# A change to a kernel

A Trainium2 kernel in raw Bass. Each change is traced through the code before it is run; then its result is given, and at the end why.

## The inputs

The reference program's inputs, by name, type and shape:

~~~text
x: float32 [3125, 256]
src: int32 [50000]
dst: int32 [50000]
edge_weight: float32 [50000]
node_vec1: float32 [3125, 1]
node_vec1_n2: float32 [3125, 1]
L0_gnn_weight: float32 [256, 256]
L0_gnn_bias: float32 [256]
L1_gnn_W1: float32 [256, 256]
L1_gnn_att_src1: float32 [4, 64]
L1_gnn_att_dst1: float32 [4, 64]
L1_gnn_b1: float32 [256]
L1_gnn_W2: float32 [256, 256]
L1_gnn_att_src2: float32 [1, 256]
L1_gnn_att_dst2: float32 [1, 256]
L1_gnn_b2: float32 [256]
L2_gnn_W_self: float32 [256, 256]
L2_gnn_W_neigh: float32 [256, 256]
L3_gnn_W: float32 [256, 256]
L3_gnn_att_src: float32 [4, 64]
L3_gnn_att_dst: float32 [4, 64]
L3_gnn_bias: float32 [256]
~~~

## The kernel

This version passes the check below. Parts that the changes do not touch are left out, as marked.

~~~python
import numpy as np
import concourse.bass as bass
from concourse import mybir
from contextlib import ExitStack
fp32 = mybir.dt.float32
bf16 = mybir.dt.bfloat16
i32 = mybir.dt.int32
u8 = mybir.dt.uint8
ALU = mybir.AluOpType
ACT = mybir.ActivationFunctionType
X = mybir.AxisListType.X
P = 128
# ... lines 13 to 18 left out
        self.engine, self.sem, self.n = engine, sem, 0
    def step(self, instruction):
        instruction.then_inc(self.sem, 1)
        self.n = self.n + 1
    def link(self, instruction):
        self.step(instruction)
        self.engine.wait_ge(self.sem, self.n)
def gnn_kernel(nc, a, out):
    N, F = a["x"].shape
    E = a["src"].shape[0]
    K2 = F // P
    NT = -(-N // P)
    LAST = N - (NT - 1) * P
    NP = NT * P
    QB = 4
    U = 8
    C = -(-(E + 1) // (P * U)) * U
    Q = C // QB
    EP = C * P
    CX = C + NT - 1
    CX = -(-CX // U) * U
    PAD = NP - 1
    H = a["L1_gnn_att_src1"].shape[0]
    CH = F // H
    AUX = 2 * H + 1
# ... lines 44 to 48 left out
    GROUP = 8
    RING = 7
    PIECE = GROUP * P
    PN = C // GROUP
# ... lines 53 to 56 left out
    one_hots = nc.dram_tensor("one_hots", (2, PN, P, PIECE), bf16, kind="Internal").ap()
    low_rows = nc.dram_tensor("low_rows", (2, EP), u8, kind="Internal").ap()
    top = ExitStack()
    names = [0]
    def sb(stack, name, shape, dt):
        names[0] += 1
        return stack.enter_context(nc.sbuf_tensor(f"{name}_{names[0]}", shape, dt))
    def banks(stack, name, n):
        names[0] += 1
        return [stack.enter_context(nc.psum_tensor(f"{name}_{names[0]}_{i}", [P, 512], fp32)) for i in range(n)]
    def sem(stack, name):
        names[0] += 1
        s = stack.enter_context(nc.semaphore(f"{name}_{names[0]}"))
        stack.callback(lambda: nc.sync.sem_clear(s))
        return s
    with top:
        ident = sb(top, "ident", [P, P], fp32)
        iota = sb(top, "iota", [P, P], fp32)
        part = sb(top, "part", [P, 1], fp32)
        ones = sb(top, "ones", [P, P], fp32)
        row0 = sb(top, "row0", [P, P], fp32)
        hot_hi = [sb(top, "hot_hi", [P, NT, C], u8)]
        gidx_d = sb(top, "gidx_d", [P, CX], fp32)
        gidx_s = sb(top, "gidx_s", [P, CX], fp32)
        local_d = sb(top, "local_d", [P, CX], fp32)
        local_s = sb(top, "local_s", [P, CX], fp32)
        w_s = sb(top, "w_s", [P, CX], fp32)
# ... lines 84 to 90 stand in the diff
        join_f = sb(top, "join_f", [H, C], fp32)
        join_b = sb(top, "join_b", [H, C], fp32)
        gate_f = sb(top, "gate_f", [H, C], fp32)
        gate_b = sb(top, "gate_b", [H, C], fp32)
        hot_begin = sb(top, "hot_begin", [P, NT - 1, P], bf16)
        edge_aux = sb(top, "edge_aux", [P, CX, AUX], fp32)
        def row_broadcast(vec, rows=P):
            return vec.partition_broadcast(rows)
        slot_done = [top.enter_context(nc.semaphore(f"slot_done{s}")) for s in range(U)]
        slots_used = [0]
        sort_done = top.enter_context(nc.semaphore("sort_done"))
        with ExitStack() as ph, nc.Block() as block:
            made = sem(ph, "made")
            @block.gpsimd
            def _(pool):
                pool.iota(iota[:, :], [[1, P]], 0, 0, allow_small_or_imprecise_dtypes=True).then_inc(made, 1)
# ... lines 107 to 115 left out
        with ExitStack() as ph:
# ... lines 117 to 119 left out
            rows_f = sb(ph, "rows_f", [Q, 2, QB * P], fp32)
            rows_w = sb(ph, "rows_w", [Q, QB * P], fp32)
            edge = sb(ph, "edge", [P, 2, C], fp32)
# ... lines 123 to 126 left out
            hi_rep = sb(ph, "hi_rep", [P, 2, C], fp32)
            next_first = sb(ph, "next_first", [Q, QB], fp32)
            chunk_first = sb(ph, "chunk_first", [H, C], fp32)
            chunk_last = sb(ph, "chunk_last", [H, C], fp32)
# ... lines 131 to 138 stand in the diff
            hot_hi.append(sb(ph, "hot_hi_d", [P, NT, C], u8))
            unsorted = sb(ph, "unsorted", [1, 1], i32)
            with ExitStack() as st, nc.Block() as block:
# ... lines 142 to 148 left out
                summed = sem(st, "summed")
                sv = sem(st, "dve_chain")
# ... lines 151 to 180 left out
                def _(pe):
                    pe.wait_ge(counted, 1)
                    nc.tensor.matmul(ps[0][0:1, 0:1], falls_row[:, :], ones[0:Q, 0:1], start=True, stop=True).then_inc(summed, 1)
            with ExitStack() as st, nc.Block() as block:
                KN = 14
                KP = EP // KN
                COLS = QB * P
# ... lines 188 to 190 left out
                own = sb(st, "own", [Q, COLS], fp32)
# ... lines 192 to 206 left out
                back = sem(st, "back")
                sv = sem(st, "dve_chain")
# ... lines 209 to 238 left out
                def _(dve):
                    with dve.If(dve.value_load(unsorted[0:1, 0:1], min_val=0, max_val=1)):
# ... lines 241 to 249 left out
                        for n in range(KN):
# ... lines 251 to 262 left out
                            dve.sem_inc(keys_used, 1)
# ... lines 264 to 266 left out
                        dve.sem_inc(ranked, 1)
                        dve.wait_ge(back, 16)
                        v.step(dve.tensor_copy(rows_i[:, 0, :], rec[:, :, 2]))
# ... lines 270 to 276 stand in the diff
                turned = sem(st, "turned")
                stored = sem(st, "stored")
# ... lines 279 to 286 stand in the diff
                    sp.dma_start(dst_padded.rearrange("(b q p) -> q b p", b=QB, p=P),
                                 rows_f[:, 1, :].rearrange("q (b p) -> q b p", p=P)).then_inc(stored, 16)
                    for w in range(2):
# ... lines 290 to 293 left out
                    with nc.allow_non_contiguous_dma(reason="one value per chunk"):
# ... lines 295 to 299 left out
                        for b in range(QB):
                            n = Q if b < QB - 1 else Q - 1
                            at = b * Q + 1
# ... lines 303 to 305 left out
                def _(dve):
# ... lines 307 to 319 left out
                    to = rows_f[:, 1, :].rearrange("q (b p) -> q b p", p=P)
# ... lines 321 to 338 left out
                    dve.sem_inc(counted, 1)
                    v.step(dve.tensor_copy(gidx_d[:, 0:C], edge[:, 0, :]))
                    v.step(dve.tensor_copy(record[:, :, 0], edge[:, 1, :]))
                    v.step(dve.tensor_copy(record[:, :, 1], edge_w[:, :]))
# ... lines 343 to 354 stand in the diff
                    d = rows_f[:, 1, :].rearrange("q (b p) -> q b p", p=P)
                    v.link(dve.tensor_tensor(rf[:, 0, :, 1:P], d[:, :, 1:P], d[:, :, 0:P - 1], ALU.is_equal))
                    v.step(dve.tensor_scalar(last_rows[:, :, 0:P - 1], rf[:, 0, :, 1:P], -1.0, 1.0, ALU.mult, ALU.add))
# ... lines 358 to 365 left out
                    dve.sem_inc(last_made, 1)
                    v.link(dve.tensor_tensor(join_f[:, 1:C], chunk_first[:, 1:C], chunk_last[:, 0:C - 1], ALU.is_equal))
                    v.link(dve.tensor_scalar(join_b[:, 0:C - 1], join_f[:, 1:C], -1.0, BIG, ALU.add, ALU.mult))
                    v.link(dve.tensor_copy(join_f[:, 1:C], join_b[:, 0:C - 1]))
                    v.link(dve.tensor_tensor(gate_f[:, :], chunk_first[:, :], chunk_last[:, :], ALU.is_equal))
# ... lines 371 to 376 stand in the diff
                def _(pe):
                    pe.wait_ge(cast, 2)
                    for n, rows in enumerate((rows_f[:, 0, :], rows_f[:, 1, :], rows_w[:, :])):
                        for b in range(QB):
                            last = nc.tensor.transpose(ps[n][:, b * Q:(b + 1) * Q], rows[:, b * P:(b + 1) * P], ident[0:Q, 0:Q])
                        last.then_inc(turned, 1)
# ... lines 383 to 388 stand in the diff
                    last.then_inc(turned, 1)
            with ExitStack() as st, nc.Block() as block:
                ps = banks(st, "place", 4)
                hot = sb(st, "hot", [P, NT, C], bf16)
                place = sb(st, "place", [P, NT, C], fp32)
                before = sb(st, "before", [P, P], bf16)
# ... lines 395 to 398 left out
                summed = sem(st, "summed")
                sv = sem(st, "dve_chain")
                placed = sem(st, "placed")
                @block.gpsimd
                def _(pool):
                    pool.memset(ones_b[:, :], 1.0).then_inc(const_made, 1)
                    pool.memset(before[:, :], -1.0).then_inc(const_made, 1)
                    pool.wait_ge(const_made, 2)
                    pool.affine_select(out=before[:, :], in_=before[:, :], compare_op=ALU.is_ge, fill=0.0, base=0,
                                       pattern=[[-1, P]], channel_multiplier=1).then_inc(const_made, 1)
# ... lines 409 to 435 left out
            with ExitStack() as st, nc.Block() as block:
# ... lines 437 to 440 left out
                hot = sb(st, "hot", [P, RING, PIECE], bf16)
# ... lines 442 to 482 left out
                def _(pool):
                    with pool.Fori(0, C // U) as i:
                        for s in range(U):
                            pool.wait_ge(staged, 2 * U * i + 2 * s + 2)
                            pool.nop(nofuse=True)
                            pool.indirect_dma_start(out=records, out_offset=bass.IndirectOffsetOnAxis(ap=i_slot[:, s:s + 1], axis=0),
                                                    in_=r_slot[:, s, :], in_offset=None).then_inc(slot_done[s], 16)
                    for s in range(U):
# ... lines 491 to 503 stand in the diff
                    sp.dma_start(rec_rows[:, :, :, :].rearrange("q b p k -> q b (p k)"),
                                 records.rearrange("(b q p) k -> q b (p k)", b=QB, p=P)).then_inc(back, 16)
                @block.tensor
                def _(pe):
                    pe.wait_ge(back, 16)
                    for k in range(3):
# ... lines 510 to 515 stand in the diff
                def _(dve):
                    v = Chain(dve, sv)
                    dve.wait_ge(turned, 1)
# ... lines 519 to 523 left out
                    v.link(dve.tensor_copy(hi_f[:, 0, :], hi_i[:, 0, :]))
                    dve.sem_inc(hi_made, 1)
                    v.step(dve.tensor_copy(tile_s[:, 0:C], hi_i[0:1, 0, :]))
# ... lines 527 to 559 stand in the diff
            hot_made = sem(st, "hot_made")
            turned = sem(st, "turned")
            taken = sem(st, "taken")
            @block.vector
            def _(dve):
                for n in range(0, NT - 1, 4):
                    u = n // 4 % 2
                    dve.tensor_tensor(hot[:, u, :, :], iota[:, :].unsqueeze(1).broadcast_to([P, 4, P]),
                                      local_d[:, C + n:C + n + 4].unsqueeze(2).broadcast_to([P, 4, P]), ALU.is_equal).then_inc(hot_made, 1)
                    if n >= 4:
                        dve.wait_ge(turned, n // 4)
                        dve.tensor_copy(hot_begin[:, n - 4:n, :].rearrange("p t e -> p (t e)"), ps[1 - u][:, :]).then_inc(taken, 1)
                dve.wait_ge(turned, (NT - 1) // 4)
                dve.tensor_copy(hot_begin[:, NT - 5:NT - 1, :].rearrange("p t e -> p (t e)"), ps[((NT - 1) // 4 - 1) % 2][:, :]).then_inc(taken, 1)
            @block.tensor
            def _(pe):
                for n in range(0, NT - 1, 4):
# ... lines 577 to 580 left out
                    for k in range(4):
                        last = nc.tensor.transpose(ps[u][:, k * P:(k + 1) * P], hot[:, u, k, :], ident[:, :])
# ... lines 583 to 585 left out
        alphas = sb(top, "alphas", [P, NT, 2 * H], fp32)
# ... lines 587 to 592 left out
            def _(dve):
                dve.memset(x_sb[:, NT - 1, :], 0.0).then_inc(zeroed, 1)
                dve.memset(norm[:, :], 0.0).then_inc(zeroed, 1)
            @block.sync
            def _(sp):
                sp.wait_ge(zeroed, 2)
                sp.dma_start(x_sb[:, 0:NT - 1, :], a["x"][0:(NT - 1) * P, :].rearrange("(t p) f -> p t f", p=P)).then_inc(loaded, 16)
                sp.dma_start(x_sb[0:LAST, NT - 1, :], a["x"][(NT - 1) * P:N, :]).then_inc(loaded, 16)
                with nc.allow_non_contiguous_dma(reason="one value per node"):
                    sp.dma_start(norm[:, 0:NT - 1], a["node_vec1"][0:(NT - 1) * P, :].rearrange("(t p) o -> p (t o)", p=P)).then_inc(loaded, 16)
                    sp.dma_start(norm[0:LAST, NT - 1:NT], a["node_vec1"][(NT - 1) * P:N, :]).then_inc(loaded, 16)
                sp.wait_ge(loaded, 64)
# ... lines 605 to 615 left out
                sv = sem(st, "dve_chain")
# ... lines 617 to 630 left out
                def _(act):
                    act.wait_ge(var_made, 1)
                    act.activation(dev[:, :], var[:, :], ACT.Sqrt).then_inc(dev_made, 1)
                    act.wait_ge(scale_made, 1)
                    for t in range(NT):
                        act.activation(f_all[:, t, :], x_sb[:, t, :], ACT.Relu, bias=shift[:, t:t + 1], scale=rstd[:, t:t + 1])
        def load_weights(parts, attention=None, nh=0):
# ... lines 638 to 641 left out
                sv = sem(st, "dve_chain")
                @block.sync
                def _(sp):
                    for n, w in enumerate(parts):
                        sp.dma_start(W_sb[:, :, n * F:(n + 1) * F], w.rearrange("(k p) f -> p k f", p=P)).then_inc(loaded, 16)
                    for n, vector in enumerate(attention or ()):
                        sp.dma_start(vec[:, n, :], row_broadcast(vector.rearrange("h c -> (h c)"))).then_inc(loaded, 16)
                    sp.wait_ge(loaded, 16 * (len(parts) + len(attention or ())))
# ... lines 650 to 659 left out
        def project(f_all, cols, put, n_puts, table, table_src, scale=None):
            with ExitStack() as st, nc.Block() as block:
# ... lines 662 to 664 left out
                turned = sem(st, "turned")
                f_ready = sem(st, "f_ready")
                product = sem(st, "product")
# ... lines 668 to 689 left out
                def _(dve):
                    for t in range(NT):
                        dve.wait_ge(turned, t + 1)
                        if t >= 2:
                            dve.wait_ge(product, t - 1)
                        dve.tensor_copy(f_t[:, t % 2, :], ps_t[t % 2][:, 0:F]).then_inc(f_ready, 1)
                @block.scalar
                def _(act):
                    for t in range(NT):
                        act.wait_ge(product, t + 1)
                        put(act, t, ps_h[t % 2], taken)
                if table is not None:
                    @block.sync
                    def _(sp):
                        step = 5
                        for t in range(0, NT, step):
                            sp.wait_ge(taken, n_puts * (t + step))
                            sp.dma_start(table[t * P:(t + step) * P, :].rearrange("(t p) f -> p t f", p=P),
                                         table_src[:, t:t + step, :]).then_inc(stored, 16)
                        sp.wait_ge(stored, 16 * (NT // step))
        def split(v, parts, rest, table):
            dve = v.engine
            v.link(dve.tensor_copy(parts[:, 0, :, :], table))
            v.link(dve.tensor_tensor(rest[:, 0, :, :], table, parts[:, 0, :, :], ALU.subtract))
# ... lines 714 to 836 stand in the diff
                ps = banks(st, "ps", 8)
                rows = sb(st, "rows", [Q, H * QB * P], fp32)
                run_f = sb(st, "run_f", [Q, H * QB * P], fp32)
# ... lines 840 to 843 left out
                turned = sem(st, "turned")
# ... lines 845 to 848 left out
                sv = sem(st, "dve_chain")
# ... lines 850 to 852 left out
                def _(pe):
                    for h in range(nh):
                        for b in range(QB):
                            last = nc.tensor.transpose(ps[h][0:Q, b * P:(b + 1) * P], at_src[:, b * Q:(b + 1) * Q, h], ident[:, :])
                    last.then_inc(turned, 1)
                    pe.wait_ge(ran, 1)
                    for n, (tile, p) in enumerate(((run_f, P - 1), (run_b, 0))):
                        for b in range(QB):
                            last = nc.tensor.transpose(ps[4 + n][0:nh, b * Q:(b + 1) * Q], rows_v(tile)[:, :, b, p], ident[0:Q, 0:Q])
# ... lines 862 to 874 left out
                def _(dve):
# ... lines 876 to 900 left out
                    dve.sem_inc(ran, 1)
                    dve.wait_ge(turned, 4)
                    for h in range(nh):
                        v.step(dve.tensor_copy(top_src[:, :, h], ps[h][:, 0:C]))
                    dve.wait_ge(sv, v.n)
# ... lines 906 to 910 left out
                    v.link(dve.scalar_tensor_tensor(s, s, NEG_SLOPE, s, ALU.mult, ALU.max))
                    v.link(dve.tensor_tensor(d, m, d, ALU.add))
                    v.link(dve.scalar_tensor_tensor(d, d, NEG_SLOPE, d, ALU.mult, ALU.max))
# ... lines 914 to 922 stand in the diff
                    act.wait_ge(ready, 1)
                    act.activation(edge_aux[:, 0:C, 0:nh], at_src[:, :, 0:nh], ACT.Exp).then_inc(exped, 1)
        def aggregate(acc, table, index, local, tiles, weight=None, nh=0, aux=None, n_aux=0):
            W = F + n_aux
            with ExitStack() as st, nc.Block() as block:
# ... lines 928 to 931 left out
                hot = sb(st, "hot", [P, U, P], fp32)
# ... lines 933 to 938 left out
                product = sem(st, "product")
# ... lines 940 to 945 left out
                def _(act):
                    with act.Fori(0, iters) as i:
                        for s in range(U):
                            act.wait_ge(row_used, U * i + s + 1)
                            act.activation(i_slot[:, s:s + 1], index[:, bass.ds(U * i + s, 1)], ACT.Copy).then_inc(staged, 1)
                            if nh:
                                act.wait_ge(product, U * i + s + 1)
                                act.activation(msg[:, s:s + 1, F:W], aux[:, bass.ds(U * i + s, 1), 0:n_aux], ACT.Copy).then_inc(aux_put, 1)
                @block.gpsimd
                def _(pool):
                    with pool.Fori(0, iters) as i:
                        for s in range(U):
                            pool.wait_ge(staged, U * i + s + 1)
                            pool.nop(nofuse=True)
                            pool.indirect_dma_start(out=rows[:, s, 0:F], out_offset=None, in_=table,
                                                    in_offset=bass.IndirectOffsetOnAxis(ap=i_slot[:, s:s + 1], axis=0)).then_inc(row_in[s], 16)
# ... lines 962 to 1023 left out
        def gat_combine(acc, nh, bias, finish, temps):
            ch = F // nh
            with ExitStack() as st, nc.Block() as block:
# ... lines 1027 to 1031 left out
                sv = sem(st, "dve_chain")
                finish_sem = sem(st, "finish")
                @block.sync
                def _(sp):
                    sp.dma_start(vec[:, :], row_broadcast(bias)).then_inc(loaded, 16)
                @block.scalar
                def _(act):
                    act.wait_ge(ready, 1)
                    act.activation(small[:, 0:2, :, :], small[:, 0:2, :, :], ACT.Exp).then_inc(exped, 1)
                    finish(None, act, None, None, finish_sem)
                @block.vector
                def _(dve):
# ... lines 1044 to 1072 left out
                    dve.wait_ge(sv, v.n)
# ... lines 1074 to 1076 left out
        def put_h(act, t, bank, taken, nh=0, scale=None):
            if scale is None:
                act.activation(h_sb[:, t, :], bank[:, 0:F], ACT.Copy).then_inc(taken, 1)
            else:
                act.activation(h_sb[:, t, :], bank[:, 0:F], ACT.Copy, scale=scale[:, t:t + 1]).then_inc(taken, 1)
            if nh:
                act.activation(alphas[:, t, 0:2 * nh], bank[:, F:F + 2 * nh], ACT.Copy).then_inc(taken, 1)
        def attention_layer(table, nh, temps_scope, bias, finish):
# ... lines 1085 to 1092 stand in the diff
            work = sb(temps_scope, "work", [P, NT, F], fp32)
            gat_combine(acc, nh, bias, finish, work)
        with ExitStack() as ls:
            load_weights([a["L0_gnn_weight"]])
# ... lines 1097 to 1102 left out
            with ExitStack() as st, nc.Block() as block:
                vec = sb(st, "vec", [P, F], fp32)
                loaded = sem(st, "loaded")
                sv = sem(st, "dve_chain")
                @block.sync
                def _(sp):
                    sp.dma_start(vec[:, :], row_broadcast(a["L0_gnn_bias"])).then_inc(loaded, 16)
                @block.vector
                def _(dve):
                    v = Chain(dve, sv)
                    dve.wait_ge(loaded, 16)
                    v.link(dve.tensor_tensor(acc[:, :, :], acc[:, :, :], vec[:, :].unsqueeze(1).broadcast_to([P, NT, F]), ALU.add))
                    v.link(dve.scalar_tensor_tensor(x_sb[:, :, :], acc[:, :, :], 0.0, x_sb[:, :, :], ALU.max, ALU.add))
# ... lines 1116 to 1158 left out
                    sv = sem(st, "dve_chain")
# ... lines 1160 to 1169 left out
                    def _(sp):
                        for t in range(0, NT, 5):
                            sp.wait_ge(kept, t + 5)
                            sp.dma_start(tables[3][t * P:(t + 5) * P, :].rearrange("(t p) f -> p t f", p=P), neigh[:, t:t + 5, :]).then_inc(stored, 16)
                        sp.wait_ge(stored, 16 * (NT // 5))
# ... lines 1175 to 1178 left out
                sv = sem(st, "dve_chain")
# ... lines 1180 to 1202 left out
            def _(sp):
                sp.dma_start(out[0:(NT - 1) * P, :].rearrange("(t p) f -> p t f", p=P), x_sb[:, 0:NT - 1, :]).then_inc(stored, 16)
                sp.dma_start(out[(NT - 1) * P:N, :], x_sb[0:LAST, NT - 1, :]).then_inc(stored, 16)
                sp.wait_ge(stored, 32)
# ... lines 1207 to 1222 left out
~~~

## The check

Each version is built for the chip and then run in the instruction-level simulator with its race detector on. The run must end, and the outputs must be finite and agree with the reference within bounds. A version can fail by a data race, a semaphore race, a deadlock, NaN or inf, wrong values, a read of memory that it has not written, or a refusal by the build. The simulator fills memory that was never written with NaN and refuses most reads of bytes that still belong to an earlier tile.

## Change 1, to the kernel above

~~~diff
--- before.py
+++ after.py
@@ -84,7 +84,7 @@
         tile_d = sb(top, "tile_d", [1, CX], i32)
         tile_s = sb(top, "tile_s", [1, CX], i32)
         begin_d = sb(top, "begin_d", [1, NT], i32)
-        begin_s = sb(top, "begin_s", [1, NT], i32)
+        hot_tile = sb(top, "hot_tile", [NT, CX], bf16)
         is_last = sb(top, "is_last", [P, C], fp32)
         reset_f = sb(top, "reset_f", [Q, H * QB * P], fp32)
         reset_b = sb(top, "reset_b", [Q, H * QB * P], fp32)
@@ -131,8 +131,14 @@
             tile_first = sb(ph, "tile_first", [Q, QB], fp32)
             last_rows = sb(ph, "last_rows", [Q, QB, P], fp32)
             counts = sb(ph, "counts", [P, 2, NT], fp32)
-            begins = sb(ph, "begins", [1, 2, NT], fp32)
-            begins_i = sb(ph, "begins_i", [1, 2, NT], i32)
+            begins = sb(ph, "begins", [P, 2, NT], fp32)
+            begins_i = sb(ph, "begins_i", [P, 2, NT], i32)
+            begin_i = sb(ph, "begin_i", [P, 2, NT], i32)
+            begin_f = sb(ph, "begin_f", [P, 2, NT], fp32)
+            within = sb(ph, "within", [P, 2, NT], fp32)
+            to_local = sb(ph, "to_local", [P, 2, NT - 1], fp32)
+            chunk_of_row = sb(ph, "chunk_of_row", [Q, QB], fp32)
+            begin_pick = sb(ph, "begin_pick", [Q, 2, QB, NT], fp32)
             record = sb(ph, "record", [P, C, 4], fp32)
             rank = sb(ph, "rank", [P, C], fp32)
             rank_i = sb(ph, "rank_i", [P, C], i32)
@@ -270,7 +276,7 @@
                         v.step(dve.tensor_copy(rows_i[:, 1, :], rec[:, :, 0]))
                         v.link(dve.tensor_copy(rows_w[:, :], rec[:, :, 1]))
             with ExitStack() as st, nc.Block() as block:
-                ps = banks(st, "edges", 5)
+                ps = banks(st, "edges", 6)
                 cleared = sem(st, "cleared")
                 loaded = sem(st, "loaded")
                 cast = sem(st, "cast")
@@ -279,8 +285,14 @@
                 looked = sem(st, "looked")
                 spread = sem(st, "spread")
                 last_made = sem(st, "last_made")
+                picks_made = sem(st, "picks_made")
+                picked = sem(st, "picked")
+                rows_known = sem(st, "rows_known")
                 sv = sem(st, "dve_chain")
                 counted = sem(st, "counted")
+                @block.gpsimd
+                def _(pool):
+                    pool.iota(chunk_of_row[:, :], [[Q, QB]], 0, 1, allow_small_or_imprecise_dtypes=True).then_inc(rows_known, 1)
                 @block.sync
                 def _(sp):
                     sp.wait_ge(cast, 2)
@@ -343,12 +355,31 @@
                     v.step(dve.tensor_copy(record[:, :, 2], edge[:, 0, :]))
                     dve.wait_ge(spread, 1)
                     for w in range(2):
-                        v.link(dve.tensor_tensor_scan(begins[:, w, :], ones[0:1, 0:NT], ps[3][0:1, w * NT:(w + 1) * NT], 0.0,
+                        v.link(dve.tensor_tensor_scan(begins[:, w, :], ones[:, 0:NT], ps[3][:, w * NT:(w + 1) * NT], 0.0,
                                                       ALU.mult, ALU.add))
                     v.link(dve.tensor_copy(begins_i[:, :, :], begins[:, :, :]))
-                    v.step(dve.tensor_scalar(begin_s[:, :], begins_i[:, 0, :], 7, None, ALU.logical_shift_right))
-                    v.step(dve.tensor_scalar(begin_d[:, :], begins_i[:, 1, :], 7, None, ALU.logical_shift_right))
+                    v.step(dve.tensor_scalar(begin_d[:, :], begins_i[0:1, 1, :], 7, None, ALU.logical_shift_right))
+                    v.link(dve.tensor_scalar(begin_i[:, :, :], begins_i[:, :, :], 7, None, ALU.logical_shift_right))
+                    v.step(dve.tensor_copy(begin_f[:, :, :], begin_i[:, :, :]))
+                    v.link(dve.tensor_scalar(begins_i[:, :, :], begins_i[:, :, :], P - 1, None, ALU.bitwise_and))
+                    v.link(dve.tensor_copy(within[:, :, :], begins_i[:, :, :]))
+                    v.link(dve.tensor_scalar(within[:, :, :], within[:, :, :], 0.0, -2.0 * NP, ALU.is_equal, ALU.mult))
+                    for w in range(2):
+                        v.step(dve.scalar_tensor_tensor(to_local[:, w, :], iota[:, 1:NT], -float(P), within[:, w, 0:NT - 1], ALU.mult, ALU.add))
+                    dve.wait_ge(rows_known, 1)
+                    for w in range(2):
+                        for b in range(QB):
+                            v.step(dve.tensor_scalar(begin_pick[:, w, b, :], begin_f[0:Q, w, :], chunk_of_row[:, b:b + 1], None, ALU.is_equal))
+                    dve.wait_ge(sv, v.n)
+                    dve.sem_inc(picks_made, 1)
+                    for col, empty in ((gidx_d, 0.0), (local_d, -1.0), (gidx_s, 0.0), (local_s, -1.0), (w_s, 0.0), (tile_d, 0), (tile_s, 0)):
+                        v.step(dve.memset(col[:, C:CX], empty))
+                    v.link(dve.memset(hot_tile[:, C:CX], 0.0))
+                    v.step(dve.tensor_copy(tile_d[:, C:C + NT - 1], iota[0:1, 1:NT]))
+                    v.step(dve.tensor_copy(tile_s[:, C:C + NT - 1], iota[0:1, 1:NT]))
+                    v.step(dve.tensor_scalar(hot_tile[:, C:C + NT - 1], iota[0:NT, 1:NT], part[0:NT, 0:1], None, ALU.is_equal))
                     v.link(dve.tensor_copy(hi_rep[:, 1, :], ps[4][:, 0:C]))
+                    v.step(dve.tensor_scalar(hot_tile[:, 0:C], hi_rep[0:NT, 1, :], part[0:NT, 0:1], None, ALU.is_equal))
                     v.step(dve.scalar_tensor_tensor(local_d[:, 0:C], hi_rep[:, 1, :], -float(P), edge[:, 1, :], ALU.mult, ALU.add))
                     rf = reset_f[:, :].rearrange("q (h r p) -> q h r p", h=H, p=P)
                     rb = reset_b[:, :].rearrange("q (h r p) -> q h r p", h=H, p=P)
@@ -371,6 +402,9 @@
                     v.link(dve.tensor_scalar(gate_b[:, :], gate_f[:, :], -1.0, BIG, ALU.add, ALU.mult))
                     v.link(dve.tensor_tensor(gate_f[:, :], gate_b[:, :], join_f[:, :], ALU.add))
                     v.link(dve.tensor_tensor(gate_b[:, :], gate_b[:, :], join_b[:, :], ALU.add))
+                    dve.wait_ge(picked, 1)
+                    v.step(dve.tensor_copy(gidx_d[:, C:C + NT - 1], ps[5][:, 0:NT - 1]))
+                    v.step(dve.tensor_tensor(local_d[:, C:C + NT - 1], ps[5][:, NT:2 * NT - 1], to_local[:, 1, :], ALU.add))
                     dve.wait_ge(turned, 4)
                     v.link(dve.tensor_copy(is_last[:, :], ps[0][:, 0:C]))
                 @block.tensor
@@ -383,6 +417,12 @@
                     pe.wait_ge(counted, 1)
                     nc.tensor.matmul(ps[3][:, 0:2 * NT], ones[:, :], counts[:, :, :].rearrange("p w t -> p (w t)"), start=True, stop=True)
                     nc.tensor.matmul(ps[4][:, 0:C], row0[:, :], hi_f[:, 1, :], start=True, stop=True).then_inc(spread, 1)
+                    pe.wait_ge(picks_made, 1)
+                    for k in range(2):
+                        for b in range(QB):
+                            last = nc.tensor.matmul(ps[5][:, k * NT:(k + 1) * NT], rows_f[:, k, b * P:(b + 1) * P], begin_pick[:, 1, b, :],
+                                                    start=(b == 0), stop=(b == QB - 1))
+                    last.then_inc(picked, 1)
                     pe.wait_ge(last_made, 1)
                     for b in range(QB):
                         last = nc.tensor.transpose(ps[0][:, b * Q:(b + 1) * Q], last_rows[:, b, :], ident[0:Q, 0:Q])
@@ -491,13 +531,13 @@
                         pool.wait_ge(slot_done[s], 16 * (C // U))
             slots_used[0] += C // U
             with ExitStack() as st, nc.Block() as block:
-                ps = banks(st, "back", 4)
+                ps = banks(st, "back", 5)
                 rec_rows = sb(st, "rec_rows", [Q, QB, P, 4], fp32)
-                near = sb(st, "near", [P, 2, NT], fp32)
                 back = sem(st, "back")
                 turned = sem(st, "turned")
                 hi_made = sem(st, "hi_made")
                 spread = sem(st, "spread")
+                picked = sem(st, "picked")
                 sv = sem(st, "dve_chain")
                 @block.sync
                 def _(sp):
@@ -510,6 +550,11 @@
                         for b in range(QB):
                             last = nc.tensor.transpose(ps[k][:, b * Q:(b + 1) * Q], rec_rows[:, b, :, k], ident[0:Q, 0:Q])
                     last.then_inc(turned, 1)
+                    for k in range(3):
+                        for b in range(QB):
+                            last = nc.tensor.matmul(ps[4][:, k * NT:(k + 1) * NT], rec_rows[:, b, :, k], begin_pick[:, 0, b, :],
+                                                    start=(b == 0), stop=(b == QB - 1))
+                    last.then_inc(picked, 1)
                     pe.wait_ge(hi_made, 1)
                     nc.tensor.matmul(ps[3][:, 0:C], row0[:, :], hi_f[:, 0, :], start=True, stop=True).then_inc(spread, 1)
                 @block.vector
@@ -527,33 +572,10 @@
                     dve.wait_ge(spread, 1)
                     v.link(dve.tensor_copy(hi_rep[:, 0, :], ps[3][:, 0:C]))
                     v.link(dve.scalar_tensor_tensor(local_s[:, 0:C], hi_rep[:, 0, :], -float(P), edge[:, 0, :], ALU.mult, ALU.add))
-                    for col in (gidx_d, gidx_s, w_s):
-                        v.step(dve.memset(col[:, C:CX], 0.0))
-                    for col in (local_d, local_s):
-                        v.step(dve.memset(col[:, C:CX], -1.0))
-                    for col in (tile_d, tile_s):
-                        v.step(dve.memset(col[:, C:CX], 0))
-                    dve.wait_ge(sv, v.n)
-                    for t in range(NT - 1):
-                        for begin, w, pairs in ((begin_d, 1, ((gidx_d, gidx_d), (local_d, edge[:, 1, :]))),
-                                                (begin_s, 0, ((gidx_s, gidx_s), (w_s, w_s), (local_s, edge[:, 0, :])))):
-                            c = dve.value_load(begin[0:1, t:t + 1], min_val=0, max_val=C - 1)
-                            for to, of in pairs:
-                                v.step(dve.tensor_copy(to[:, C + t:C + t + 1], of[:, bass.ds(c, 1)]))
-                            v.step(dve.tensor_copy(near[:, w, t:t + 1], hi_rep[:, w, bass.ds(c, 1)]))
-                        v.step(dve.memset(tile_d[:, C + t:C + t + 1], t + 1))
-                        v.step(dve.memset(tile_s[:, C + t:C + t + 1], t + 1))
-                    dve.wait_ge(sv, v.n)
-                    own = sb(st, "own", [P, NT - 1], fp32)
-                    off = sb(st, "off", [P, NT - 1], fp32)
-                    for t in range(NT - 1):
-                        v.step(dve.memset(off[:, t:t + 1], float(P * (t + 1))))
-                    dve.wait_ge(sv, v.n)
-                    for w, col in ((0, local_s), (1, local_d)):
-                        v.link(dve.tensor_scalar(own[:, :], near[:, w, 0:NT - 1], float(P), None, ALU.mult))
-                        v.link(dve.tensor_tensor(own[:, :], own[:, :], off[:, :], ALU.is_equal))
-                        v.link(dve.scalar_tensor_tensor(own[:, :], own[:, :], -2.0 * NP, off[:, :], ALU.mult, ALU.subtract))
-                        v.link(dve.tensor_tensor(col[:, C:C + NT - 1], col[:, C:C + NT - 1], own[:, :], ALU.add))
+                    dve.wait_ge(picked, 1)
+                    v.step(dve.tensor_copy(gidx_s[:, C:C + NT - 1], ps[4][:, 0:NT - 1]))
+                    v.step(dve.tensor_copy(w_s[:, C:C + NT - 1], ps[4][:, NT:2 * NT - 1]))
+                    v.link(dve.tensor_tensor(local_s[:, C:C + NT - 1], ps[4][:, 2 * NT:3 * NT - 1], to_local[:, 0, :], ALU.add))
         with ExitStack() as st, nc.Block() as block:
             ps = banks(st, "turn", 2)
             hot = sb(st, "hot", [P, 2, 4, P], fp32)
@@ -714,123 +736,144 @@
             v.link(dve.tensor_copy(parts[:, 1, :, :], rest[:, 0, :, :]))
             v.link(dve.tensor_tensor(rest[:, 1, :, :], rest[:, 0, :, :], parts[:, 1, :, :], ALU.subtract))
             v.link(dve.tensor_copy(parts[:, 2, :, :], rest[:, 1, :, :]))
-        def load_pieces(sp, which, hot, hot_in, product, per_piece):
-            with sp.Fori(0, PN // RING) as i:
+        def load_pieces(queue, which, hot, hot_in, product, per_piece):
+            with queue.Fori(0, PN // RING) as i:
                 for r in range(RING):
                     n = RING * i + r
-                    sp.wait_ge(product, per_piece * (n + 1))
-                    sp.dma_start(hot[:, r, :], one_hots[which, bass.ds(n, 1), :, :].rearrange("o p e -> p (o e)")).then_inc(hot_in[r], 16)
-        def look_up_src(nh, found):
+                    queue.wait_ge(product, per_piece * (n + 1))
+                    queue.dma_start(hot[:, r, :], one_hots[which, bass.ds(n, 1), :, :].rearrange("o p e -> p (o e)")).then_inc(hot_in[r], 16)
+        def for_begins(engine, body):
+            for t0 in range(0, NT - 1, 8):
+                n = min(8, NT - 1 - t0)
+                _, at = nc.values_load_multi_w_load_instructions(
+                    begin_d[0:1, t0:t0 + n], engines=(engine,), min_val=0, max_val=C - 1,
+                    skip_runtime_bounds_check_because="a place in the edge list, shifted")
+                for k in range(n):
+                    body(t0 + k, at[k])
+        def look_up(nh, at_src, at_dst):
             W = NT * nh
             G = 4 if nh > 1 else GROUP
             per_piece = GROUP // G
+            DEPTH = 4
+            KD = 3 * nh
             with ExitStack() as st, nc.Block() as block:
                 parts = sb(st, "parts", [P, 3, NT, nh], bf16)
                 rest = sb(st, "rest", [P, 2, NT, nh], fp32)
-                hot = sb(st, "hot", [P, RING, PIECE], bf16)
+                turned_parts = sb(st, "turned_parts", [NT, 3, nh, P], bf16)
+                turned_rest = sb(st, "turned_rest", [NT, 2, nh, P], fp32)
+                turned_al = sb(st, "turned_al", [NT, nh, P], fp32)
+                met = sb(st, "met", [P, CX, 3, nh], bf16)
+                hot_s = sb(st, "hot_s", [P, RING, PIECE], bf16)
+                hot_d = sb(st, "hot_d", [P, RING, PIECE], bf16)
                 picked = sb(st, "picked", [P, RING, G, nh, NT], fp32)
-                ps = banks(st, "ps", RING)
-                hot_in = [sem(st, f"hot_in{r}") for r in range(RING)]
-                product = sem(st, "product")
+                beyond = sb(st, "beyond", [P, NT - 1, nh], fp32)
+                ps_s = banks(st, "ps_s", DEPTH + 1)
+                ps_d = banks(st, "ps_d", 2)
+                ps_m = banks(st, "ps_m", 1)[0]
+                src_in = [sem(st, f"src_in{r}") for r in range(RING)]
+                dst_in = [sem(st, f"dst_in{r}") for r in range(RING)]
+                src_product = sem(st, "src_product")
+                dst_product = sem(st, "dst_product")
+                begin_product = sem(st, "begin_product")
+                turned = sem(st, "turned")
+                split_made = sem(st, "split_made")
+                tile_product = sem(st, "tile_product")
+                met_made = sem(st, "met_made")
                 masked = sem(st, "masked")
-                summed = sem(st, "summed")
+                src_summed = sem(st, "src_summed")
+                dst_summed = sem(st, "dst_summed")
                 sv = sem(st, "dve_chain")
+                def bank_d(r):
+                    return ps_d[r % 2][:, 0:GROUP * KD]
                 @block.sync
                 def _(sp):
-                    load_pieces(sp, 0, hot, hot_in, product, per_piece)
+                    load_pieces(sp, 0, hot_s, src_in, src_product, per_piece)
+                @block.scalar
+                def _(act):
+                    for n in range(KD):
+                        act.wait_ge(tile_product, n + 1)
+                        act.activation(met[:, :, n // nh, n % nh], ps_s[n % (DEPTH + 1)][:, 0:CX], ACT.Copy).then_inc(met_made, 1)
+                    load_pieces(act, 1, hot_d, dst_in, dst_product, 1)
                 @block.vector
                 def _(dve):
                     v = Chain(dve, sv)
                     v.link(dve.memset(picked[:, 0, 0, 0, :], 0.0))
-                    dve.sem_inc(product, RING * per_piece)
+                    dve.sem_inc(src_product, RING * per_piece)
+                    dve.sem_inc(dst_product, RING)
+                    dve.wait_ge(turned, 1)
+                    v.link(dve.tensor_copy(turned_al[:, :, :].rearrange("t h p -> t (h p)"), ps_m[0:NT, 0:nh * P]))
+                    split(v, turned_parts, turned_rest, turned_al[:, :, :])
+                    dve.sem_inc(split_made, 1)
                     split(v, parts, rest, alphas[:, :, 0:nh])
-                    dve.sem_inc(summed, RING)
+                    dve.sem_inc(split_made, 1)
+                    dve.sem_inc(src_summed, RING)
+                    dve.sem_inc(dst_summed, RING)
                     dve.sem_inc(masked, RING)
                     def add_up(k, at):
                         dve.wait_ge(masked, RING + k + 1)
-                        dve.tensor_reduce(found[:, bass.ds(k * G, G), 0:nh], picked[:, at, :, :, :], X, ALU.add).then_inc(summed, 1)
+                        dve.tensor_reduce(at_src[:, bass.ds(k * G, G), 0:nh], picked[:, at, :, :, :], X, ALU.add).then_inc(src_summed, 1)
                     with dve.Fori(0, PN // RING) as i:
                         for n in range(RING * per_piece):
                             k = RING * per_piece * i + n
                             at = n % RING
-                            dve.wait_ge(product, RING * per_piece + k + 1)
-                            dve.wait_ge(summed, k + 1)
+                            dve.wait_ge(src_product, RING * per_piece + k + 1)
+                            dve.wait_ge(src_summed, k + 1)
                             dve.tensor_tensor(
                                 picked[:, at, :, :, :].rearrange("p c h t -> p c t h"),
-                                ps[at][:, 0:G * W].rearrange("p (c t h) -> p c t h", c=G, h=nh),
+                                ps_s[n % (DEPTH + 1)][:, 0:G * W].rearrange("p (c t h) -> p c t h", c=G, h=nh),
                                 hot_hi[0][:, :, bass.ds(k * G, G)].rearrange("p t c -> p c t").unsqueeze(3).broadcast_to([P, G, NT, nh]),
                                 ALU.mult).then_inc(masked, 1)
+                            if n % per_piece == 0:
+                                r = n // per_piece
+                                m = RING * i + r
+                                dve.wait_ge(dst_product, RING + m + 1)
+                                dve.tensor_reduce(at_dst[:, bass.ds(m * GROUP, GROUP), 0:nh],
+                                                  bank_d(r).rearrange("p (c k h) -> p c h k", c=GROUP, k=3), X, ALU.add).then_inc(dst_summed, 1)
                             if n:
                                 add_up(k - 1, (n - 1) % RING)
                         add_up(k, at)
-                    dve.wait_ge(summed, RING + PN * per_piece)
+                    dve.wait_ge(begin_product, 1)
+                    v.link(dve.tensor_reduce(beyond[:, :, :], ps_m[:, 0:(NT - 1) * KD].rearrange("p (c k h) -> p c h k", k=3, h=nh), X, ALU.add))
+                    dve.wait_ge(dst_summed, RING + PN)
+                    for_begins(mybir.EngineType.DVE, lambda t, c: v.link(
+                        dve.tensor_tensor(at_dst[:, bass.ds(c, 1), 0:nh], at_dst[:, bass.ds(c, 1), 0:nh], beyond[:, t:t + 1, :], ALU.add)))
+                    dve.wait_ge(src_summed, RING + PN * per_piece)
                 @block.tensor
                 def _(pe):
-                    with pe.Fori(0, PN // RING) as i:
-                        for r in range(RING):
-                            pe.wait_ge(hot_in[r], 16 * i + 16)
-                            for j in range(per_piece):
-                                n = per_piece * r + j
-                                at = n % RING
-                                pe.wait_ge(masked, RING * per_piece * i + n + 1)
-                                for g in range(G):
-                                    for k in range(3):
-                                        last = nc.tensor.matmul(ps[at][:, g * W:(g + 1) * W], hot[:, r, (j * G + g) * P:(j * G + g + 1) * P],
-                                                                parts[:, k, :, :].rearrange("p t h -> p (t h)"), start=(k == 0), stop=(k == 2))
-                                last.then_inc(product, 1)
-        def look_up_dst(nh, found):
-            with ExitStack() as st, nc.Block() as block:
-                parts = sb(st, "parts", [P, 3, NT, nh], bf16)
-                rest = sb(st, "rest", [P, 2, NT, nh], fp32)
-                hot = sb(st, "hot", [P, RING, PIECE], bf16)
-                beyond = sb(st, "beyond", [P, NT - 1, nh], fp32)
-                ps = banks(st, "ps", RING + 1)
-                hot_in = [sem(st, f"hot_in{r}") for r in range(RING)]
-                product = sem(st, "product")
-                begin_product = sem(st, "begin_product")
-                summed = sem(st, "summed")
-                sv = sem(st, "dve_chain")
-                @block.sync
-                def _(sp):
-                    load_pieces(sp, 1, hot, hot_in, product, 1)
-                @block.vector
-                def _(dve):
-                    v = Chain(dve, sv)
-                    v.link(dve.memset(beyond[:, 0, :], 0.0))
-                    dve.sem_inc(product, RING)
-                    split(v, parts, rest, alphas[:, :, nh:2 * nh])
-                    dve.sem_inc(summed, RING)
-                    with dve.Fori(0, PN // RING) as i:
-                        for r in range(RING):
-                            n = RING * i + r
-                            dve.wait_ge(product, RING + n + 1)
-                            dve.tensor_reduce(found[:, bass.ds(n * GROUP, GROUP), 0:nh],
-                                              ps[r][:, 0:GROUP * 3 * nh].rearrange("p (c k h) -> p c h k", c=GROUP, k=3), X, ALU.add).then_inc(summed, 1)
-                    dve.wait_ge(begin_product, 1)
-                    v.link(dve.tensor_reduce(beyond[:, :, :], ps[RING][:, 0:(NT - 1) * 3 * nh].rearrange("p (c k h) -> p c h k", k=3, h=nh), X, ALU.add))
-                    dve.wait_ge(summed, RING + PN)
+                    for h in range(nh):
+                        last = nc.tensor.transpose(ps_m[0:NT, h * P:(h + 1) * P], alphas[:, :, nh + h], ident[:, :])
+                    last.then_inc(turned, 1)
+                    pe.wait_ge(split_made, 1)
+                    for n in range(KD):
+                        if n > DEPTH:
+                            pe.wait_ge(met_made, n - DEPTH)
+                        nc.tensor.matmul(ps_s[n % (DEPTH + 1)][:, 0:CX], turned_parts[:, n // nh, n % nh, :], hot_tile[:, :],
+                                         start=True, stop=True).then_inc(tile_product, 1)
+                    pe.wait_ge(met_made, KD)
+                    pe.wait_ge(split_made, 2)
                     for t in range(NT - 1):
-                        c = dve.value_load(begin_d[0:1, t:t + 1], min_val=0, max_val=C - 1)
-                        v.link(dve.tensor_tensor(found[:, bass.ds(c, 1), 0:nh], found[:, bass.ds(c, 1), 0:nh], beyond[:, t:t + 1, :], ALU.add))
-                @block.tensor
-                def _(pe):
-                    pe.wait_ge(summed, RING)
-                    for t in range(NT - 1):
-                        last = nc.tensor.matmul(ps[RING][:, t * 3 * nh:(t + 1) * 3 * nh], hot_begin[:, t, :],
-                                                parts[:, :, t + 1, :], start=True, stop=True)
+                        last = nc.tensor.matmul(ps_m[:, t * KD:(t + 1) * KD], hot_begin[:, t, :],
+                                                met[:, C + t, :, :].rearrange("p k h -> p (k h)"), start=True, stop=True)
                     last.then_inc(begin_product, 1)
                     with pe.Fori(0, PN // RING) as i:
                         for r in range(RING):
-                            n = RING * i + r
-                            _, at = nc.values_load_multi_w_load_instructions(
-                                tile_d[0:1, bass.ds(n * GROUP, GROUP)], engines=(mybir.EngineType.PE,), min_val=0, max_val=NT - 1,
-                                skip_runtime_bounds_check_because="a tile is a node's number shifted")
-                            pe.wait_ge(hot_in[r], 16 * i + 16)
-                            pe.wait_ge(summed, n + 1)
+                            m = RING * i + r
+                            pe.wait_ge(dst_in[r], 16 * i + 16)
+                            pe.wait_ge(dst_summed, m + RING)
                             for g in range(GROUP):
-                                last = nc.tensor.matmul(ps[r][:, g * 3 * nh:(g + 1) * 3 * nh], hot[:, r, g * P:(g + 1) * P],
-                                                        parts[:, :, bass.ds(at[g], 1), :].rearrange("p k o h -> p k (o h)"), start=True, stop=True)
-                            last.then_inc(product, 1)
+                                last = nc.tensor.matmul(bank_d(r)[:, g * KD:(g + 1) * KD], hot_d[:, r, g * P:(g + 1) * P],
+                                                        met[:, bass.ds(m * GROUP + g, 1), :, :].rearrange("p o k h -> p (o k h)"), start=True, stop=True)
+                            last.then_inc(dst_product, 1)
+                            pe.wait_ge(src_in[r], 16 * i + 16)
+                            for j in range(per_piece):
+                                n = per_piece * r + j
+                                at = n % (DEPTH + 1)
+                                pe.wait_ge(masked, RING * per_piece * i + n + 1 + RING - DEPTH)
+                                for g in range(G):
+                                    for k in range(3):
+                                        last = nc.tensor.matmul(ps_s[at][:, g * W:(g + 1) * W], hot_s[:, r, (j * G + g) * P:(j * G + g + 1) * P],
+                                                                parts[:, k, :, :].rearrange("p t h -> p (t h)"), start=(k == 0), stop=(k == 2))
+                                last.then_inc(src_product, 1)
         def edge_softmax(nh, at_src, at_dst):
             L = nh * QB * P
             with ExitStack() as st, nc.Block() as block:
@@ -914,9 +957,8 @@
                     v.link(dve.tensor_tensor(s, s, d, ALU.subtract))
                     dve.sem_inc(ready, 1)
                     dve.wait_ge(exped, 1)
-                    for t in range(NT - 1):
-                        c = dve.value_load(begin_d[0:1, t:t + 1], min_val=0, max_val=C - 1)
-                        v.step(dve.tensor_copy(edge_aux[:, C + t:C + t + 1, :], edge_aux[:, bass.ds(c, 1), :]))
+                    for_begins(mybir.EngineType.DVE, lambda t, c: v.step(
+                        dve.tensor_copy(edge_aux[:, C + t:C + t + 1, :], edge_aux[:, bass.ds(c, 1), :])))
                     dve.wait_ge(sv, v.n)
                 @block.scalar
                 def _(act):
@@ -1085,8 +1127,7 @@
             with ExitStack() as st:
                 at_src = sb(st, "at_src", [P, C, nh], fp32)
                 at_dst = sb(st, "at_dst", [P, C, nh], fp32)
-                look_up_src(nh, at_src)
-                look_up_dst(nh, at_dst)
+                look_up(nh, at_src, at_dst)
                 edge_softmax(nh, at_src, at_dst)
             acc = sb(temps_scope, "acc", [P, NT, F + 2 * nh + 1], fp32)
             aggregate(acc, table, gidx_d, local_d, tile_d, nh=nh, aux=edge_aux, n_aux=2 * nh + 1)
~~~

### Trace

1. Hunks in order.
   - `begin_s` goes and `hot_tile` [NT, CX] bf16 comes.
   - `begins` and `begins_i` grow to P partitions. New: `begin_i`, `begin_f`, `within`, `to_local`, `chunk_of_row`, `begin_pick`.
   - The "edges" block takes 6 banks, three semaphores and a Pool iota. Its DVE part computes picks, fills C:CX and builds `hot_tile`. Its PE part fills `ps[5]`.
   - The "back" block takes 5 banks. PE fills `ps[4]`, and the `value_load` copies go.
   - `look_up_src` and `look_up_dst` merge into `look_up`: 5+2+1 banks, two rings, `met`.
   - `edge_softmax` uses `for_begins`. `attention_layer` calls `look_up`.

2. Broadcast counts. `ps[3][:, 0:2 * NT]` comes from `ones[:, :]` as lhsT, so all 128 rows are written, and `spread` is attached to the later matmul on in-order PE. The scan over `ps[3][:, ...]` has SBUF data0 and a single PSUM input, which is legal. `begin_d` reads row 0 of `begins_i`. The following link on `begin_i` waits for both before `begins_i` is ANDED in place. `begin_f` reads only `begin_i`.

3. Does `within` equal the old `near` test? Old: the column is suppressed when chunk c's first edge is in tile t+1. With begin = 128c and a nonempty tile the two agree. With begin = 128c+5 the first edge is in tile <= t, and both keep the column. With an empty tile t+1 on a boundary, old local values are >=128 or otherwise unmatched, and new ones are shifted by -2NP. Neither matches iota. The rule is equivalent.

4. Picks. The iota gives `Q*b + q`, which is the chunk of row q in block b, as in `"(b q p) -> q b p"`. `begin_pick[:, w, b, :]` is one-hot over rows and blocks. Four matmuls accumulate per k with start at b=0. The k=1 start clears bits in the bank but not k=0's finished data, as the Trainium skill's PSUM page states. Columns 50 and 75 fit one bank for NT=25 (NT-1 divides by 4 and NT by 5, so 25 is the likely size).
   - k=0 is source to `gidx_d`; k=1 is destination to `local_d`.
   - In "back", record fields 0,1,2 are destination, weight, source. They go to `gidx_s`, `w_s`, `local_s`, as the old copies did.

5. Ordering of picks. `dve.wait_ge(rows_known, 1)` covers the Pool write. `dve.wait_ge(sv, v.n)` precedes `sem_inc(picks_made, 1)`. PE waits `picks_made`, then signals `picked`, then waits `last_made`. DVE makes `last_made` before it waits `picked`, so no cycle exists. The C:CX memsets are followed by the linked `hot_tile` memset, so the later column writes come after them. The final `is_last` link covers the two stepped writes. `begin_pick` lives in `ph` and reaches "back" through block ends.

6. `hot_tile`. Columns 0:C compare `hi_rep` row values with `part`. Columns C..C+NT-2 compare `iota` 1..NT-1, giving tile t+1, and the rest is 0. So every column is written. The matmul of `turned_parts` [NT,128] by `hot_tile` [NT,CX] gives `met[p,c]` as the bf16 part for node p of chunk c's tile. One term times 1.0 stays exact when ACT casts it. CX must be <=512: C<=504 in multiples of 56 follows from the rings and Q<=128. C=504 would give CX=528, so the margin depends on E. C=448 gives 472. The old use of `ps[4][:, 0:C]` bounds only C, so a small build risk stays.

7. `met` phase, nh=4, KD=12. n=5 reuses bank 0 and waits `met_made` 1; n=11 reuses bank 1 and waits 7, where n=6 was the last user. This holds. `met_made, KD` precedes reuse by the main loop. For nh=1, n runs 0..2 with no waits needed. `ps_m` holds nh*128 <= 512 columns; DVE's copy is finished before `split_made`, and PE writes it again only after that.

8. Main loop, nh=4, per_piece=2, 14 per trip. PE for global k waits masked >= k+1+7-4, so masks 0..k-4 are complete. k=5 bank 0: masks 0..1 done, user was 0. k=14 has n=0, bank 0; the last user is n=10, and the wait gives 0..10. k=15 needs 11 and has it; k=17 needs 13 and has it. k=18 takes bank 4, last used by 9. The bank jump is covered by DEPTH=4.

9. nh=1, per_piece=1, 7 per trip (if such a layer exists). n=5 is bank 0, n=6 bank 1, and k=7 takes bank 0 again. The masked wait gives only masks 0..3, so is mask 5 still reading? PE first waits `dst_summed, m + RING` = 14, which needs destination reductions 0..6. On DVE, reduction 6 stands after masks 5 and 6 in a strict FIFO. So mask 5 has finished. For k=8, bank 1, reduction 7 is needed, and `add_up(6)` before it waited on mask 6 explicitly. The k=7 case rests on DVE completion order rather than its own semaphore. That is the thinnest link, though the skill's FIFO statement supports it.

10. Destination banks. `bank_d(r)` puts r=6 and the next r=0 both in bank 0, but m waits for all m earlier reductions, so even one bank would do. Liveness: PE makes destination m, then source k=2m. DVE waits source k, masks, then reduces m. PE's source 2m needs only mask 2m-4, so nothing closes a cycle. Last trip: `add_up(k, at)` finishes, and the final waits are RING+PN and RING+PN*per_piece, which match the counts.

11. Rings. `load_pieces` waits product >= per_piece*(n+1) with RING*per_piece preset. Piece 7 waits for piece 0's matmuls in both rings. ACT starts loading only after `met`, which PE produces without `dst_in`. Presets come before PE's own increments, because PE's loop is gated by `masked` and `dst_summed`, which DVE raises later. Each semaphore then has one incrementing engine.

12. Tail. `ps_m` uses 24*12=288 columns. `met[:, C + t]` is tile t+1, the old `parts[:, :, t + 1, :]`. `beyond` is linked, and additions to possibly equal chunks c are linked one after another. `for_begins` covers t=0..7, 8..15, 16..23. The copies in `edge_softmax` write distinct columns and are followed by `wait_ge(sv, v.n)`. `begin_s` has no remaining printed reader.

13. Space. `look_up` adds one 14 KiB ring and about 11 KiB for `met` at nh=4. It is freed before `acc` and `work`. The total cannot be formed from the printed lines. PSUM is exactly 8 banks.

14. Weighing. No certain fault was found. Remaining risks are the bank reuse at k=7 with one head, CX over 512, and SBUF space. The riskiest new access is the PE write of `ps_s[at]` across the trip edge, closed by the `masked` wait for two pieces and by `pe.wait_ge(dst_summed, m + RING)` for one. The forecast is a pass, with a PSUM race as the leading alternative.

Verdict before the run: it passes the check (chance of passing: 75 in 100).

### Result

The version passed the check.

## Why change 1 passed

A near version failed with a data race:

~~~text
PsumBankConflict: PSUM bank conflict (core 0): DVE READ(ps_d_219_0) and the earlier PE WRITE(ps_d_219_0) both use PSUM bank 5, partitions 0-31, and nothing orders them: the earlier instruction is PE instruction #812 and engine DVE is only synchronized with PE instructions through #792.
Prior Instruction I-4739 :  PE Matmult out=[dt.float32@ps_d_219_0_set+180:[[512, 128], [1, 12]]] in=[dt.bfloat16@met_213_set:R[PE_tmp_4737][[4992, 128], [1, 12]], dt.bfloat16@hot_d_215_set+1920:[[7168, 128], [1, 128]]] start_tensor_calc=True stop_tensor_calc=True tile_size=(128, 128) tile_position=(0, 0)  update:S[dst_product_236]++1
[cut]
~~~

From that version to this one:

~~~diff
--- before.py
+++ after.py
@@ -785,5 +785,5 @@
                 sv = sem(st, "dve_chain")
                 def bank_d(r):
-                    return ps_d[r // 4][:, (r % 4) * GROUP * KD:(r % 4 + 1) * GROUP * KD]
+                    return ps_d[r % 2][:, 0:GROUP * KD]
                 @block.sync
                 def _(sp):
@@ -860,5 +860,5 @@
                             m = RING * i + r
                             pe.wait_ge(dst_in[r], 16 * i + 16)
-                            pe.wait_ge(dst_summed, m + 1)
+                            pe.wait_ge(dst_summed, m + RING)
                             for g in range(GROUP):
                                 last = nc.tensor.matmul(bank_d(r)[:, g * KD:(g + 1) * KD], hot_d[:, r, g * P:(g + 1) * P],
~~~

The easiest place to break was `ps_d`, where PE writes destination products and DVE reduces them. DVE presets `dst_summed` to RING = 7 and each reduction adds 1. `pe.wait_ge(dst_summed, m + RING)` therefore lets PE write group m only after reductions 0 to m-1 are complete. No `ps_d` read is outstanding then, whatever `bank_d` returns. DVE in turn waits `dst_product` RING + m + 1 before it reads.

The near version waited only `m + 1`: group 1 needed 2, already met by the preset. Its `bank_d` packed four groups of 96 columns into a bank. The message's PE write starts at column 180 = 96 + 7*12, which is group r=1, g=7 in `ps_d[0]`. The DVE read beside it was likely the reduction of group 0. Disjoint columns do not help. The PSUM skill page makes bank × quadrant the unit of collision, and the message reports the same bank, partitions 0-31.

The new wait decides the case. The `r % 2` layout with the old wait would still let group 2 meet the read of group 0 (not run). The old layout with the new wait would be ordered (not run).

The trace in hindsight. The forecast was right. Step 10 decided it: "m waits for all m earlier reductions, so even one bank would do". That is the near fault, closed by the correct line.

Step 13 is false in "about 11 KiB for `met`": the message's partition stride is 4992 bf16 elements, so 9984 bytes, 9.75 KiB. It also leaves out `turned_parts`, `turned_rest` and `turned_al`, which at nh=4 take 3072 + 4096 + 2048 bytes, 9 KiB per partition. The same stride gives CX = 4992 / 12 = 416, which settles step 6's doubt about 512 columns. The pass settles the space doubt for the build.

Step 4's NT=25 was a guess, and CX = 416 fits it (392 + 24). Step 9's one-head case rests on DVE completing in order. The simulator accepted the version, which settles nothing about the chip.

To carry over. When a change puts several PE products in PSUM banks that DVE also reads, subtract the semaphore's preset from each PE wait and check that the remaining count covers every outstanding read of that bank, disjoint columns included.
